# A change to a kernel

A Trainium2 kernel in raw Bass. Each change is traced through the code before it is run; then its result is given, and at the end why.

## The inputs

From the reference program:

~~~python
kernel_name = 'mk_gnn_preln_d4_gnn_r8_c96fd2'
~~~

The reference program's inputs, by name, type and shape:

~~~text
x: float32 [12500, 96]
src: int32 [200000]
dst: int32 [200000]
edge_attr_96: float32 [200000, 96]
L0_gnn_W0: float32 [2, 96, 96]
L0_gnn_b0: float32 [2, 96]
L0_gnn_W1: float32 [2, 96, 96]
L0_gnn_b1: float32 [2, 96]
L0_gnn_W2: float32 [2, 192, 96]
L0_gnn_b2: float32 [2, 96]
L1_gnn_W: float32 [96, 96]
L1_gnn_b: float32 [96]
L2_gnn_W1: float32 [96, 96]
L2_gnn_b1: float32 [96]
L2_gnn_W2: float32 [96, 96]
L2_gnn_b2: float32 [96]
L2_gnn_W3: float32 [96, 96]
L2_gnn_b3: float32 [96]
L3_gnn_Wm1: float32 [192, 96]
L3_gnn_bm1: float32 [96]
L3_gnn_Wm2: float32 [96, 96]
L3_gnn_bm2: float32 [96]
L3_gnn_Wu1: float32 [192, 96]
L3_gnn_bu1: float32 [96]
L3_gnn_Wu2: float32 [96, 96]
L3_gnn_bu2: float32 [96]
~~~

## The kernel

This version passes the check below. Parts that the changes do not touch are left out, as marked.

~~~python
from contextlib import ExitStack
import concourse.bass as bass
from concourse import mybir
F32 = mybir.dt.float32
I32 = mybir.dt.int32
I16 = mybir.dt.int16
BF16 = mybir.dt.bfloat16
FP8 = mybir.dt.float8e4
U8 = mybir.dt.uint8
ALU = mybir.AluOpType
ACT = mybir.ActivationFunctionType
AX = mybir.AxisListType.X
N, D = 12500, 96
E = 200000
NP, NJ = 125, 100
CH = 10
PAIRS = NJ // CH // 2
P = 128
TPG = 8
GE = P * TPG
GROUPS = -(-E // GE)
LAST = E - GE
# ... lines 23 to 52 stand in the diff
    with ctx:
        def sb(name, shape, dt=F32):
            return ctx.enter_context(nc.sbuf_tensor(name, shape, dt))
        def sem(name):
            return ctx.enter_context(nc.semaphore(name))
# ... lines 58 to 66 left out
        keys = dram("keys", (1, DT * P + 2 * P))
        amat = nc.dram_tensor("amat", (DB * P * NJ * WIN, 1), U8, kind="Internal").ap()
        amat_rows = amat.rearrange("(r n) a -> r (n a)", n=NJ * WIN)
        out_rows = out.rearrange("(p j) f -> p (j f)", j=NJ)
        AGG = sb("AGG", [D + 1, N + WIN])
# ... lines 72 to 78 stand in the diff
        CW = CH * D
        XC = work[:, 0:CW]
        SQ = work[:, CW:2 * CW]
        H = [work[:, (2 + k) * CW:(3 + k) * CW] for k in range(2)]
        SW = CH * NP
        AGS = [work[0:D + 1, 4 * CW + k * SW:4 * CW + (k + 1) * SW] for k in range(2)]
        HTS = [work[0:D + 1, 4 * CW + (2 + k) * SW:4 * CW + (3 + k) * SW] for k in range(2)]
        QB = G[:, :, :, :].rearrange("p k i f -> p (k i f)")[:, 0:CW]
# ... lines 87 to 93 stand in the diff
        OH = [work[:, k * TPG * WIN:(k + 1) * TPG * WIN].rearrange("p (i w) -> p i w", i=TPG) for k in range(2)]
        ATTR = [work[:, 2048 + k * TPG * D:2048 + (k + 1) * TPG * D] for k in range(2)]
        OHT = work[:, 3584:3584 + GE]
# ... lines 97 to 100 left out
        XTAB = work[:, 1600:1600 + 3 * GROUPS].rearrange("p (c g) -> p c g", c=3)
        XEQ = work[:, 2200:2200 + GROUPS]
        XM = work[:, 2400:2400 + GROUPS]
# ... lines 104 to 110 stand in the diff
        st = [small[:, c * 2 * CH:(c + 1) * 2 * CH] for c in range(4)]
        ident = sb("ident", [P, P])
        ones = sb("ones", [P, P])
        IOF = sb("IOF", [P, GROUPS])
# ... lines 115 to 137 left out
        C_ROW, CX_ROW, BASE_F, NE_ROW = (rowf[:, k * GROUPS:(k + 1) * GROUPS] for k in range(4))
        def wt(k, rows=D + 1, n=1):
# ... lines 140 to 149 left out
        PS = ctx.enter_context(nc.psum_tensor("PS", [P, 8, 512], F32))
# ... lines 151 to 154 left out
        s_const = sem("s_const")
# ... lines 156 to 179 left out
        n_ev = sem("n_ev")
# ... lines 181 to 201 left out
        e_msg = sem("e_msg")
# ... lines 203 to 209 stand in the diff
        s_addr = sem("s_addr")
        s_kb = [sem(f"s_kb{k}") for k in range(2)]
        s_cnt = sem("s_cnt")
        s_fill = sem("s_fill")
# ... lines 214 to 216 left out
        d_ld = [sem(f"d_ld{m}") for m in range(AC)]
        d_mm = sem("d_mm")
        d_cp = sem("d_cp")
        d_turn = sem("d_turn")
        d_add = sem("d_add")
# ... lines 222 to 225 left out
            sem(n) for n in ("x_ld", "x_turn", "x_oht", "x_q2e", "x_add", "x_pre", "x_rel", "x_out", "x_msg"))
# ... lines 227 to 232 stand in the diff
        NONE = "the tables are built on the chip from destinations in range"
        def cols(view, j0, n=CH):
            return view[:, 0:N].rearrange("f (p j) -> f j p", j=NJ)[:, bass.ds(j0, n), :]
# ... lines 236 to 241 left out
        def parts_of(c):
            rows = PARTS[0:NP, bass.ds(c * (CH * PW), CH * PW)].rearrange("p (j q) -> p j q", q=PW)
# ... lines 244 to 251 left out
        block = ctx.enter_context(nc.Block())
        ET = mybir.EngineType
        @block.sync
        def _(sp):
# ... lines 256 to 263 left out
            sp.dma_start(LAST_I[:, 0:GROUPS - 1], d2[:, :, GE - 1], allow_slow_non_contiguous=True).then_inc(s_rows, 16)
            first = (GROUPS - 1) * GE
# ... lines 266 to 269 left out
            for dst, name in ((MS, "src"), (MD, "dst")):
                sp.dma_start(dst[0:MR, :].bitcast(I32).rearrange("r (b e) -> r b e", b=MB),
                             t[name][0:DT * P].rearrange("(b r e) -> r b e", b=MB, e=P)).then_inc(s_m, 16)
# ... lines 273 to 290 left out
            for k, name in enumerate(("L2_gnn_b1", "L2_gnn_b2", "L2_gnn_b3")):
                sp.dma_start(b_l2[k], row(t[name]).to_broadcast([P, D])).then_inc(s_w, 16)
            stores = [0]
            def node_stores(phase):
                b, m = phase * NCH, 1 + (PHASES[phase] in ("l0b", "l1"))
                with sp.Fori(0, PAIRS) as i:
                    for k in range(2):
                        c = i * 2 + k
                        sp.wait_ge(n_h, c + (b + 1))
                        sp.dma_start(table_rows[:, bass.ds(c * CW, CW)], H[k][0:NP, :]).then_inc(s_store, 16)
                        if m == 2:
                            sp.dma_start(xres[:, bass.ds(c * CW, CW)], XL[k][0:NP, :]).then_inc(s_store, 16)
                        sp.wait_ge(s_store, c * (16 * m) + (stores[0] + m) * 16)
                        sp.sem_inc(n_st, 1)
# ... lines 305 to 311 stand in the diff
                         MF1[0:MR, :].rearrange("r (b e) -> r b e", b=MB)).then_inc(s_key, 16)
            sp.wait_ge(s_key, 48)
# ... lines 314 to 324 stand in the diff
                    sp.nop(nofuse=True)
                    sp.dma_start(AB[m], amat_rows[bass.ds(d * P, P), m * ACW:(m + 1) * ACW]
                                 ).then_inc(d_ld[m], 16)
            def scattered(d, groups=None):
                for k in range(FLY):
                    if groups is None:
                        sp.wait_ge(s_scat[k], d * (16 * 2 * TPG // FLY) + 16 * (AHEAD * TPG // FLY))
# ... lines 332 to 350 stand in the diff
                with sp.If(n_extra > 0):
                    sp.wait_ge(x_acc, 1 + EXTRA)
            sp.dma_start(degs, AGG[D:D + 1, 0:N]).then_inc(s_degd, 16)
            sp.wait_ge(s_degd, 16)
            sp.dma_start(DEG[0:NP, :], degs.rearrange("a (p j) -> (a p) j", j=NJ)).then_inc(s_degl, 16)
# ... lines 356 to 362 left out
            with sp.Fori(0, PAIRS) as i:
                for k in range(2):
                    c = i * 2 + k
                    sp.wait_ge(n_pqc, c + 3)
                    sp.dma_start(table_rows[:, bass.ds(c * CW, CW)], H[k][0:NP, :]).then_inc(s_store, 16)
                    sp.dma_start(q_rows[:, bass.ds(c * CW, CW)], QB[0:NP, :]).then_inc(s_store, 16)
                    sp.dma_start(xres[:, bass.ds(c * CW, CW)], XL[k][0:NP, :]).then_inc(s_store, 16)
# ... lines 370 to 372 left out
            sp.wait_ge(s_const, 1)
            sp.dma_start(qtable[N:N + WIN, :], QW[:, 1, :]).then_inc(s_x, 16)
# ... lines 375 to 377 left out
            def edge_loads(g, row, k):
# ... lines 379 to 381 left out
                sp.dma_start(QW[:, k, :], qtable[bass.ds(base, WIN), :]).then_inc(e_q[k], 16)
# ... lines 383 to 387 left out
            with sp.If(n_extra > 0):
                sp.wait_ge(e_acc, 2 + GROUPS)
                with sp.Fori(0, EXTRA) as j:
# ... lines 391 to 394 left out
                    sp.dma_start(QW[:, 0, :], qtable[bass.ds(base, WIN), :]).then_inc(x_ld, 16)
            with sp.Fori(0, PAIRS) as i:
                for k in range(2):
                    c = i * 2 + k
                    sp.wait_ge(n_h, c + (7 * NCH + 1))
                    sp.dma_start(out_rows[:, bass.ds(c * CW, CW)], H[k][0:NP, :]).then_inc(s_store, 16)
                    sp.wait_ge(s_store, c * 16 + (stores[0] + 1) * 16)
                    sp.sem_inc(n_st, 1)
        @block.gpsimd
        def _(pool):
            pool.memset(QW[:, :, :], 0.0).then_inc(s_const, 1)
# ... lines 406 to 420 stand in the diff
            pool.tensor_tensor(ADDR[:, :], MT[:, 0, :].bitcast(I32), MT[:, 1, :].bitcast(I32), ALU.add
# ... lines 422 to 424 left out
            def gather(k, i, done):
                pool.indirect_dma_start(G[:, k, i, 0:D], None, table,
                                        bass.IndirectOffsetOnAxis(ap=IDX[:, k, i:i + 1], axis=0)).then_inc(done, 16)
            def group(k, when, idx, done):
                pool.wait_ge(idx, when)
                pool.nop(nofuse=True)
                for i in range(TPG):
                    gather(k, i, done)
            def extras(a):
                with pool.If(n_extra > 0):
                    with pool.Fori(0, EXTRA) as j:
                        group(0, j + (a * EXTRA + 1), x_idx, x_rows[a // 4])
# ... lines 437 to 442 stand in the diff
                    pool.wait_ge(s_scat[n % FLY], 16 * ((e * TPG + n) // FLY))
                pool.indirect_dma_start(amat, bass.IndirectOffsetOnAxis(ap=ADDR[:, tile:tile + 1], axis=0),
                                        SVAL[:, tile:tile + 1], None).then_inc(s_scat[n % FLY], 16)
# ... lines 446 to 457 stand in the diff
                        group(k, i * 2 + (a * GROUPS + k + 1), a_idx, a_rows[a // 4][k])
                extras(a)
            def aggregation(a):
# ... lines 461 to 470 stand in the diff
                pool.wait_ge(n_st, 2 + 7 * NCH)
                pool.nop(nofuse=True)
# ... lines 473 to 479 left out
            def node(phase):
# ... lines 481 to 483 left out
                def load_x(c, k):
                    pool.wait_ge(n_st, c + (h0 + 1))
                    pool.nop(nofuse=True)
                    pool.dma_start(XL[k][0:NP, :], src[:, bass.ds(c * CW, CW)]).then_inc(n_xl[k], 16)
# ... lines 488 to 503 left out
                if phase and name != "fin":
                    with pool.If(fast > 0):
                        pool.wait_ge(d_add, 1 + phase * DB)
# ... lines 507 to 527 left out
        @block.scalar
        def _(act):
# ... lines 530 to 536 stand in the diff
                              ZERO.unsqueeze(1).to_broadcast([P, AC, ACW])).then_inc(s_zero, 16)
# ... lines 538 to 544 stand in the diff
                    with act.If(n_extra > 0):
                        act.wait_ge(x_acc, 1 + (a + 1) * EXTRA)
            def node(phase):
                name = PHASES[phase]
                stats = {"in": 1, "l0a": 1, "l0b": 2, "l1": 1, "l2a": 0, "l2b": 0, "l2c": 1}[name]
                turn = name in ("l1", "l2a", "l2b", "l2c")
# ... lines 551 to 567 left out
                def step(c, k):
# ... lines 569 to 583 left out
                    if turn:
# ... lines 585 to 595 left out
                        last.then_inc(n_ev, 1)
# ... lines 597 to 620 left out
            def index(g, k, when, used, done, first=0):
                act.wait_ge(used, when)
                act.nop(nofuse=True)
                act.activation(IDX[:, k, :], SRC[:, bass.ds(g * TPG + first * TPG, TPG)], ACT.Copy).then_inc(done, 1)
            def fill(e):
                act.wait_ge(s_cnt, e * TPG + 24)
# ... lines 627 to 635 stand in the diff
                        index(i * 2 + k, k, i * 2 + (a * GROUPS + k + 1), a_sum, a_idx)
            def copy_turned(when, turned, done):
# ... lines 638 to 640 left out
                last.then_inc(done, 1)
            def relu(v, pre, done):
                for b in range(2):
                    act.wait_ge(pre, v + (b + 1))
                    act.activation(RT[0:D, b * HE:(b + 1) * HE], PS[0:D, PRE_B[b], :], ACT.Relu,
                                   bias=bcols[:, 0:1]).then_inc(done, 1)
# ... lines 647 to 656 left out
            def extras(a):
                with act.If(n_extra > 0):
# ... lines 659 to 662 left out
                    with act.Fori(0, EXTRA) as j:
# ... lines 664 to 666 left out
                        act.activation(IDX[:, 0, :], SRC[:, bass.ds(g * TPG, TPG)], ACT.Copy).then_inc(x_idx, 1)
# ... lines 668 to 673 left out
            first_indices()
# ... lines 675 to 681 stand in the diff
            act.activation(DINV[0:NP, :], DEG[0:NP, :], ACT.Sqrt).then_inc(s_rt, 1)
# ... lines 683 to 704 left out
        def _(dve):
            dve.sem_inc(n_read, 2)
            dve.sem_inc(a_acc, 2)
            dve.memset(work[:, 5440:5440 + ACW // 4], 0.0).then_inc(s_zmem, 1)
# ... lines 709 to 713 left out
            def link(ins):
# ... lines 715 to 721 stand in the diff
            dve.wait_ge(s_edges, 64)
# ... lines 723 to 775 left out
            stt = dve.scalar_tensor_tensor
# ... lines 777 to 814 left out
            link(dve.tensor_tensor(ok, ok, none, ALU.mult))
            ends = md.rearrange("r (b e) -> r b e", e=P)
            link(dve.memset(col[:, 6:7], 0.0))
# ... lines 818 to 832 stand in the diff
            def node(phase):
# ... lines 834 to 837 left out
                turn = name in ("l1", "l2a", "l2b", "l2c")
# ... lines 839 to 841 left out
                def chunk(i, k):
# ... lines 843 to 848 left out
                    def stats(src, view):
# ... lines 850 to 857 left out
                        if view == 4:
                            dve.tensor_tensor(c4(XC), src, per_block(mean), ALU.add).then_inc(n_xc, 1)
                        else:
                            dve.tensor_tensor(c3(XC), src, per_block3(mean), ALU.add).then_inc(n_xc, 1)
                        dve.wait_ge(n_sq, v)
                        dve.reduce_sum(st[1][0:NP, 0:CH], c3(SQ), AX).then_inc(n_var, 1)
# ... lines 864 to 934 left out
            def accumulate(rows, base, sums):
                window = AGG[0:rows, bass.ds(base, WIN)]
# ... lines 937 to 950 left out
            def ready(a):
                dve.wait_ge(n_st, 2 + (a + 1) * NCH)
                dve.wait_ge(n_lo, 2 + (a + 1) * NCH)
                dve.wait_ge(n_tr, 2 + count["tr"])
                dve.wait_ge(n_ev, 1 + count["tr"])
                if a:
                    dve.wait_ge(n_cleared, {1: 1, 2: 2, 6: 3}.get(a, 2) * NCH)
            def make(g, k, when, used, done, first=0):
                dve.wait_ge(used, when)
                one_hot(OH[k], REL[:, bass.ds(g * TPG + first * TPG, TPG)]).then_inc(done, 1)
            def add(g, k, v, sums, accs, rows, net=False, first=0, dense=None):
                base = load(dve, ET.DVE, BASE_I[0:1, bass.ds(g + first, 1)], N - 1)
                dve.wait_ge(sums, v + 3)
                dve.wait_ge(accs, v + 2)
                if dense is not None:
                    dve.wait_ge(d_add, dense)
                accumulate(rows, base, EWIN if net else PS[0:rows, k, 0:WIN]).then_inc(accs, 1)
            def extras(a, rows, net=False):
                with dve.If(n_extra > 0):
                    with dve.Fori(0, EXTRA) as j:
# ... lines 971 to 977 left out
                        one_hot(OH[0], XREL[:, :]).then_inc(x_oh, 1)
# ... lines 979 to 982 left out
                            messages(0, j * 2, x_out, x_msg)
# ... lines 984 to 1040 stand in the diff
                with dve.Fori(0, GROUPS // 2 - 1) as i:
                    for k in range(2):
# ... lines 1043 to 1045 left out
                make(GROUPS - 1, 1, g0 + GROUPS, a_sum, a_oh)
                add(GROUPS - 2, 0, g0 + GROUPS - 2, a_sum, a_acc, rows)
# ... lines 1048 to 1080 stand in the diff
                    dve.wait_ge(e_rows[k], pair * (16 * TPG) + 16 * TPG)
                    hidden_sum(k, g * 2, e_q2e, e_add)
                def message(g, k, pair):
                    dve.wait_ge(e_attr[k], pair * 16 + 16)
# ... lines 1085 to 1100 left out
                add(GROUPS - 1, 1, GROUPS - 1, e_sum, e_acc, D, net=True)
# ... lines 1102 to 1108 stand in the diff
            assert steps[0] == COUNTED
# ... lines 1110 to 1112 left out
            link(dve.tensor_tensor(ok, ok, mdeg, ALU.mult))
            link(dve.tensor_copy(FAST[:, :], ok))
# ... lines 1115 to 1123 stand in the diff
            dve.wait_ge(s_degl, 16)
# ... lines 1125 to 1139 left out
        def _(pe):
            pe.sem_inc(n_out, 2)
# ... lines 1142 to 1148 stand in the diff
            pe.wait_ge(s_dv, SETUP_EXTRA)
# ... lines 1150 to 1167 left out
            count = {"tr": 0, "uns": 0}
            def node(phase):
                name = PHASES[phase] if phase < 7 else "fin"
                q0, h0, tr0, uns0 = (phase - 1) * NCH, phase * NCH, count["tr"], count["uns"]
                turn = name in ("l1", "l2a", "l2b", "l2c")
# ... lines 1173 to 1213 left out
                def turned(c, k):
                    pe.wait_ge(n_h, c + (h0 + 1))
                    pe.wait_ge(n_ev, c + (tr0 + 1))
# ... lines 1217 to 1222 left out
                    if name == "l2c":
                        pe.wait_ge(n_ev, c + (tr0 + 2))
# ... lines 1225 to 1238 left out
                else:
# ... lines 1240 to 1245 left out
                    turned(NCH - 2, 0)
# ... lines 1247 to 1255 stand in the diff
                for i in range(TPG):
                    last = pe.transpose(PS[:, TURN_B[i // 4], (i % 4) * P:(i % 4 + 1) * P], OH[k][:, i, :],
                                        ident[:, :])
                last.then_inc(done, 1)
            def q_to_edges(k, done):
                for i in range(TPG):
                    last = pe.matmul(PS[:, Q_B[i // 4], (i % 4) * D:(i % 4 + 1) * D], OHT[:, i * P:(i + 1) * P],
                                     QW[:, k, :], start=True, stop=True)
                    if i % 4 == 3:
                        last.then_inc(done, 1)
            def turn_hidden(v, added, done):
                for i in range(TPG):
                    if i % 4 == 0:
                        pe.wait_ge(added, v + (i // 4 + 1))
                    last = pe.transpose(PS[0:D, PRE_B[i // 4], (i % 4) * P:(i % 4 + 1) * P], PRE[:, i, :],
                                        ident[:, :])
                    if i % 4 == 3:
                        last.then_inc(done, 1)
            def edge_out(v, rel, done):
                for b in range(2):
# ... lines 1276 to 1279 left out
                    last.then_inc(done, 1)
            def message_sums(k, v, msg, done):
# ... lines 1282 to 1285 left out
                last.then_inc(done, 1)
            def group(k, v, landed, rows_sem, oh, sums, accs, rows):
                pe.wait_ge(oh, v + 1)
                pe.wait_ge(rows_sem, landed)
                pe.wait_ge(accs, v + 1)
                window_sums(k, rows, sums)
            def all_groups(a, rows):
# ... lines 1293 to 1296 left out
                with pe.If(n_extra > 0):
                    pe.wait_ge(a_acc, 2 + (a + 1) * GROUPS)
                    with pe.Fori(0, EXTRA) as j:
                        pe.wait_ge(x_oh, j + (a * EXTRA + 1))
# ... lines 1301 to 1357 stand in the diff
                    pe.wait_ge(e_q[k], pair * 16 + 16)
                    q_to_edges(k, e_q2e)
                def group(g, k, pair, last=False):
                    turn_hidden(g * 2, e_add, e_pre)
                    if not last:
                        pe.wait_ge(e_oh, g + 2)
                        turn_one_hots(1 - k, e_turn)
                    pe.wait_ge(e_acc, g + 2)
                    edge_out(g * 2, e_rel, e_out)
                    if not last:
                        q_part(g + 1, 1 - k, pair + k)
                    message_sums(k, g * 2, e_msg, e_sum)
# ... lines 1370 to 1424 left out
~~~

## The check

Each version is built for the chip and then run in the instruction-level simulator with its race detector on. The run must end, and the outputs must be finite and agree with the reference within bounds. A version can fail by a data race, a semaphore race, a deadlock, NaN or inf, wrong values, a read of memory that it has not written, or a refusal by the build. The simulator fills memory that was never written with NaN and refuses most reads of bytes that still belong to an earlier tile.

## Change 1, to the kernel above

~~~diff
--- before.py
+++ after.py
@@ -23,30 +23,34 @@
 MASKED = (GROUPS * GE - E) // TPG
 WIN = 128
 EXTRA = (N - 1) // WIN
-DG = GROUPS // 2
+DB = 55
+DG = 108
+GG = GROUPS - DG
 DT = DG * TPG
-DB = 50
-MB, MR = 7, DT // 7
+TURNS, SLOTS, SIDE = 11, 8, 5
+MB, MR = 8, DT // 8
 AC = 5
 ACW = NJ // AC * WIN
 KW = GE + 2 * P
 FAR = -1.0e6
 EPS = 1e-5
 MULT_MAX = 16.0
-PAIRED = DG // 2
 SETUP_ROWS = 11
 SETUP_EXTRA = SETUP_ROWS + 4 + 16 + 4
 SETUP_TURNED = SETUP_EXTRA + 3
 SETUP_KEYS = SETUP_TURNED + 6 + 1 + 4
 SETUP_PLACES = SETUP_KEYS + 16
 SETUP_ADDR = SETUP_PLACES + 9
-SETUP_DONE = SETUP_ADDR + 7 + 4 + 2 + 3
+SETUP_DONE = SETUP_ADDR + 7 + 4 + 2 + 3 + 1
 COUNTED = SETUP_DONE + 2
 DEGREES = COUNTED + 4 + 3
 AHEAD = 3
 FLY = 4
 ORDER = (1, 3, 5, 7, 0, 2, 4, 6)
-LAG = 2
+SHARE = [range(25 * k // SLOTS, 25 * (k + 1) // SLOTS) for k in range(SLOTS)]
+PLACE = 4
+LEAD = 5
+COUNTS = (2, 1, 1, 1, 2, 1, 1, 1)
 PW = 3 * D + 2
 def build(nc, t, out):
     ctx = ExitStack()
@@ -72,7 +76,7 @@
         PARTS = sb("PARTS", [P, NJ * PW], BF16)
         SRC = sb("SRC", [P, GROUPS * TPG], I32)
         REL = sb("REL", [P, GROUPS * TPG])
-        G = sb("G", [P, 2, TPG, D + 1])
+        G = sb("G", [P, PLACE, TPG, D + 1])
         IDX = sb("IDX", [P, 2, TPG], I32)
         QW = sb("QW", [P, 2, D])
         work = sb("work", [P, 11720])
@@ -87,7 +91,7 @@
         R1 = work[:, 8840:9800]
         XL = [work[:, 9800 + k * CW:9800 + (k + 1) * CW] for k in range(2)]
         AB = [work[:, 2048 + k * ACW // 4:2048 + (k + 1) * ACW // 4].bitcast(U8) for k in range(AC)]
-        DSB = work[:, 11400:11400 + D + 1]
+        DSB = [work[:, 11400 + k * (D + 1):11400 + (k + 1) * (D + 1)] for k in range(3)]
         KB = [work[:, 8840 + k * KW:8840 + (k + 1) * KW] for k in range(2)]
         JUNK = work[:, 5248:5248 + 3 * P // 2].bitcast(BF16)
         ZERO = work[:, 5440:5440 + ACW // 4].bitcast(U8)
@@ -104,7 +108,8 @@
         XD = work[:, 2600:2600 + 4 * P].rearrange("p (c k) -> p c k", c=4)
         WR = work[:, 4 * CW:4 * CW + 11 * D].rearrange("p (c f) -> p c f", c=11)
         WTR = work[:, 4 * CW + 11 * D:4 * CW + 11 * D + 4 * P].rearrange("p (c k) -> p c k", c=4)
-        MS, MD, MF0, MF1, MF2, MF3 = (work[:, 6300 + k * MB * P:6300 + (k + 1) * MB * P] for k in range(6))
+        MD, MF0, MF1, MF2 = (work[:, 6300 + k * MB * P:6300 + (k + 1) * MB * P] for k in range(4))
+        MS, MF3 = (PARTS[:, 2 * k * MB * P:2 * (k + 1) * MB * P].bitcast(F32) for k in range(2))
         MT = work[:, 2048:2048 + 2 * DT].rearrange("p (c t) -> p c t", c=2)
         IOI = work[:, 3200:3200 + GROUPS + 1].bitcast(I32)
         small = sb("small", [P, 2 * CH * 4])
@@ -203,7 +208,7 @@
         e_oh, e_sum, e_acc = (sem(n) for n in ("e_oh", "e_sum", "e_acc"))
         e_rows = [sem(f"e_rows{k}") for k in range(2)]
         f_oh, f_sum, f_acc = (sem(n) for n in ("f_oh", "f_sum", "f_acc"))
-        f_rows = [sem(f"f_rows{k}") for k in range(2)]
+        f_rows = [sem(f"f_rows{k}") for k in range(PLACE)]
         s_zero = sem("s_zero")
         s_m = sem("s_m")
         s_key = sem("s_key")
@@ -227,6 +232,7 @@
         TURN_B, Q_B, PRE_B, OUT_B = (0, 4), (2, 3), (5, 6), (1, 7)
         EWIN = PS[0:D, OUT_B[0], 4 * D:4 * D + WIN]
         PLACES = PS[:, 7, 4 * D:4 * D + WIN]
+        DENSE_B, DENSE_T = (2, 3, 2, 3, 5), (0, 1, 0, 1, 2)
         HE = GE // 2
         PHASES = ["in", "l0a", "l0b", "l1", "l2a", "l2b", "l2c"]
         NCH = NJ // CH
@@ -305,7 +311,7 @@
                 stores[0] += m * NCH
             sp.sem_inc(n_st, 2)
             sp.wait_ge(s_dv, SETUP_KEYS)
-            sp.wait_ge(s_const, 12)
+            sp.wait_ge(s_const, 11)
             for at in (0, P + DT * P):
                 sp.dma_start(keys[:, at:at + P], mones[:, :]).then_inc(s_key, 16)
             sp.dma_start(keys[0, P:P + DT * P].rearrange("(b r e) -> r b e", b=MB, e=P),
@@ -314,11 +320,10 @@
             node_stores(0)
             sp.wait_ge(s_ready, 1)
             n_extra = load(sp, ET.SP, NX[0:1, 0:1], EXTRA)
-            def load_keys(i):
-                for k in range(2):
-                    sp.wait_ge(s_cnt, i * 16 + (8 * k + 8))
-                    sp.dma_start(KB[k], keys[:, bass.ds((i * 2 + k) * GE, KW)].to_broadcast([P, KW])
-                                 ).then_inc(s_kb[k], 16)
+            def load_keys(pair, k):
+                sp.wait_ge(s_cnt, pair * 16 + (8 * k + 8))
+                sp.dma_start(KB[k], keys[:, bass.ds((pair * 2 + k) * GE, KW)].to_broadcast([P, KW])
+                             ).then_inc(s_kb[k], 16)
             def load_block(d, b0):
                 for m in range(AC):
                     sp.wait_ge(d_mm, d * AC + (b0 * AC + m + 1))
@@ -332,19 +337,24 @@
                     else:
                         sp.wait_ge(s_scat[k], 16 * (groups * TPG // FLY))
             sp.wait_ge(n_lo, 2 + NCH)
-            for i in range(LAG):
-                load_keys(i)
-            with sp.Fori(0, PAIRED - LAG) as d:
-                load_keys(d + LAG)
+            for e in range(7):
+                load_keys(e // 2, e % 2)
+            whole = (DG - 8) // 2
+            with sp.Fori(0, whole) as d:
+                load_keys(d + 3, 1)
+                load_keys(d + 4, 0)
                 scattered(d)
                 load_block(d, 0)
-            for d in range(PAIRED - LAG, DB):
+            for d in range(whole, DB):
+                for e in (2 * d + 7, 2 * d + 8):
+                    if e < DG:
+                        load_keys(e // 2, e % 2)
                 scattered(d, min(2 * d + AHEAD, DG))
                 load_block(d, 0)
             sp.wait_ge(s_fast, 1)
             fast = load(sp, ET.SP, FAST[0:1, 0:1], 1)
             with sp.If(fast > 0):
-                sp.wait_ge(f_acc, 2 + DG)
+                sp.wait_ge(f_acc, 2 + GG)
                 sp.wait_ge(d_add, 1 + DB)
             with sp.Else():
                 sp.wait_ge(a_acc, 2 + GROUPS)
@@ -406,15 +416,14 @@
             pool.memset(AGG[:, :], 0.0).then_inc(s_const, 1)
             pool.memset(G[:, :, :, D:D + 1], 1.0).then_inc(s_const, 1)
             pool.memset(mones[:, :], -1.0).then_inc(s_const, 1)
-            pool.memset(PARTS[0:NP, :].rearrange("p (j q) -> p j q", q=PW)[:, :, 3 * D:PW], 1.0).then_inc(s_const, 1)
-            pool.wait_ge(s_const, 5)
+            pool.wait_ge(s_const, 4)
             pool.memset(ones[:, :], 1.0).then_inc(s_const, 1)
             pool.memset(epsc[:, :], EPS).then_inc(s_const, 1)
             pool.memset(zcol[:, :], 0.0).then_inc(s_const, 1)
             pool.iota(IOI[:, 0:GROUPS], pattern=[[1, GROUPS]], base=0, channel_multiplier=0).then_inc(s_const, 1)
             pool.iota(IOI[:, GROUPS:GROUPS + 1], pattern=[[1, 1]], base=0, channel_multiplier=1).then_inc(s_const, 1)
             pool.memset(ident[:, :], 0.0).then_inc(s_const, 1)
-            pool.wait_ge(s_const, 11)
+            pool.wait_ge(s_const, 10)
             pool.affine_select(out=ident[:, :], in_=ident[:, :], compare_op=ALU.not_equal, fill=1.0,
                                base=0, pattern=[[-1, P]], channel_multiplier=1).then_inc(s_const, 1)
             pool.wait_ge(s_dv, SETUP_ADDR)
@@ -437,6 +446,10 @@
             def gather_tile(k, tile, i, done):
                 pool.indirect_dma_start(G[:, k, i, 0:D], None, table,
                                         bass.IndirectOffsetOnAxis(ap=SRC[:, tile:tile + 1], axis=0)).then_inc(done, 16)
+            def rows_of(a, g, i):
+                if i == 0 and a * GG + g > 1:
+                    pool.wait_ge(f_sum, a * GG + g - 1)
+                gather_tile(g % PLACE, (DG + g) * TPG + i, i, f_rows[g % PLACE])
             def scatter(e, n):
                 tile = e * TPG + ORDER[n]
                 if e or n >= FLY:
@@ -446,12 +459,15 @@
             def first_aggregation():
                 pool.wait_ge(n_st, 2 + NCH)
                 pool.wait_ge(s_zero, 16 * DB)
-                for g in range(DG):
-                    pool.wait_ge(s_fill, g + 1)
-                    pool.wait_ge(f_sum, g + 1)
-                    for n in range(TPG):
-                        scatter(g, n)
-                        gather_tile(g % 2, (DG + g) * TPG + n, n, f_rows[g % 2])
+                done = 0
+                for s in range(DT):
+                    if s % TPG == 0:
+                        pool.wait_ge(s_fill, s // TPG + 1)
+                    scatter(s // TPG, s % TPG)
+                    upto = (s + 1) * GG // DG
+                    for m in range(done, upto):
+                        rows_of(0, m // TPG, m % TPG)
+                    done = upto
             def all_groups(a):
                 with pool.Fori(0, GROUPS // 2) as i:
                     for k in range(2):
@@ -461,10 +477,9 @@
                 pool.wait_ge(n_st, 2 + (a + 1) * NCH)
                 pool.nop(nofuse=True)
                 with pool.If(fast > 0):
-                    for g in range(DG):
-                        pool.wait_ge(f_sum, a * DG + g + 1)
-                        for n in range(TPG):
-                            gather_tile(g % 2, (DG + g) * TPG + n, n, f_rows[g % 2])
+                    for g in range(GG):
+                        for i in range(TPG):
+                            rows_of(a, g, i)
                 with pool.Else():
                     all_groups(a)
             def edge_network():
@@ -530,7 +545,7 @@
             act.sem_inc(n_ev, 1)
             act.sem_inc(n_rel, 1)
             act.sem_inc(n_hts, 1)
-            act.wait_ge(s_const, 12)
+            act.wait_ge(s_const, 11)
             act.wait_ge(s_zmem, 1)
             with act.Fori(0, DB) as d:
                 act.dma_start(amat_rows[bass.ds(d * P, P), :].rearrange("p (m n) -> p m n", m=AC),
@@ -538,7 +553,7 @@
             count = {"xc": 0, "ev": 0, "uns": 0}
             def aggregated(a):
                 with act.If(fast > 0):
-                    act.wait_ge(f_acc, 2 + (a + 1) * DG)
+                    act.wait_ge(f_acc, 2 + (a + 1) * GG)
                     act.wait_ge(d_add, 1 + (a + 1) * DB)
                 with act.Else():
                     act.wait_ge(a_acc, 2 + (a + 1) * GROUPS)
@@ -627,9 +642,8 @@
                 act.activation(SVAL[:, e * TPG:(e + 1) * TPG].bitcast(FP8), MULT[:, e * TPG:(e + 1) * TPG], ACT.Copy,
                                saturate=False).then_inc(s_fill, 1)
             def first_indices():
-                for i in range(PAIRED):
-                    for k in range(2):
-                        fill(i * 2 + k)
+                for e in range(DG):
+                    fill(e)
             def indices(a):
                 with act.Fori(0, GROUPS // 2) as i:
                     for k in range(2):
@@ -675,7 +689,7 @@
             act.wait_ge(s_fast, 1)
             fast = load(act, ET.Activation, FAST[0:1, 0:1], 1)
             with act.If(fast == 0):
-                act.wait_ge(f_sum, 2 + DG)
+                act.wait_ge(f_sum, 2 + GG)
                 indices(0)
                 extras(0)
             act.wait_ge(s_dv, DEGREES)
@@ -715,7 +729,7 @@
                 steps[0] += 1
                 ins.then_inc(s_dv, 1)
                 dve.wait_ge(s_dv, steps[0])
-            dve.wait_ge(s_const, 12)
+            dve.wait_ge(s_const, 11)
             link(dve.tensor_copy(IOF[:, :], IOI[:, 0:GROUPS]))
             link(dve.tensor_copy(PLACES, IOI[:, 0:WIN]))
             link(dve.tensor_copy(PCOL[:, :], IOI[:, GROUPS:GROUPS + 1]))
@@ -818,15 +832,17 @@
             link(dve.tensor_tensor(f3[:, 0:MB], ends[:, :, 0], ends[:, :, P - 1], ALU.is_equal))
             link(dve.reduce_max(col[0:MR, 6:7], f3[:, 0:MB], AX))
             in_time = okrow[:, 5:6]
-            link(stt(out=NE_ROW[:, 0:PAIRED - 1], in0=IOF[0:1, 0:PAIRED - 1], scalar=-float(WIN),
-                     in1=BASE_F[:, AHEAD:AHEAD + 2 * (PAIRED - 1):2], op0=ALU.mult, op1=ALU.add))
-            link(dve.tensor_reduce(in_time, NE_ROW[:, 0:PAIRED - 1], AX, ALU.min))
+            ends_n = (DG - AHEAD + 1) // 2
+            link(stt(out=NE_ROW[:, 0:ends_n], in0=IOF[0:1, 0:ends_n], scalar=-float(WIN),
+                     in1=BASE_F[:, AHEAD:AHEAD + 2 * ends_n:2], op0=ALU.mult, op1=ALU.add))
+            link(dve.tensor_reduce(in_time, NE_ROW[:, 0:ends_n], AX, ALU.min))
             link(dve.tensor_scalar(in_time, in_time, float(WIN), None, ALU.is_ge))
             link(dve.tensor_tensor(ok, ok, in_time, ALU.mult))
             dve.wait_ge(s_addr, 1)
             dve.wait_ge(s_key, 48)
             for k in range(2):
                 link(dve.memset(HTS[k][D:D + 1, :], 1.0))
+            link(dve.memset(PARTS[0:NP, :].rearrange("p (j q) -> p j q", q=PW)[:, :, 3 * D:PW], 1.0))
             dve.sem_inc(s_ready, 1)
             assert steps[0] == SETUP_DONE
             count = {"chain": 0, "xc": 0, "tr": 0, "xl": 0}
@@ -984,57 +1000,76 @@
                         dve.wait_ge(x_sum, v)
                         accumulate(rows, base, EWIN if net else PS[0:rows, 0, 0:WIN]).then_inc(x_acc, 1)
                     dve.wait_ge(x_acc, (a + 1) * EXTRA + 1)
-            def sum_parts(d, b0, degrees=False):
-                dve.wait_ge(d_mm, d * AC + (b0 + 2) * AC)
-                if not isinstance(d, int) or d + b0:
-                    dve.wait_ge(d_turn, d + b0)
-                last = dve.tensor_reduce(DSB[:, 0:D], PS[:, 2, 0:3 * D].rearrange("p (m f) -> p f m", m=3), AX, ALU.add)
-                if degrees:
-                    last = dve.tensor_copy(DSB[:, D:D + 1], PS[:, 2, 3 * D:3 * D + 1])
-                last.then_inc(d_cp, 1)
-            def first_aggregation():
-                def values(i, k):
-                    dve.wait_ge(s_kb[k], i * 16 + 16)
+            def beside(a):
+                first = a == 0
+                rows = D + 1 if first else D
+                g0, b0, off = a * GG, a * DB, -1 if first else 0
+                def values(pair, k):
+                    dve.wait_ge(s_kb[k], pair * 16 + 16)
                     for n in range(TPG):
-                        tile = i * (2 * TPG) + (k * TPG + n)
+                        tile = pair * (2 * TPG) + (k * TPG + n)
                         dve.wait_ge(s_cnt, tile + 2 * TPG)
                         dve.tensor_scalar(JUNK, KB[k][:, n * P:(n + 3) * P], KEYC[:, bass.ds(tile, 1)], None,
                                           ALU.is_equal, ALU.add, accum_out=MULT[:, bass.ds(tile, 1)]).then_inc(s_cnt, 1)
-                def add_block(d, v):
-                    block_cols = AGG[0:D + 1, bass.ds(d * WIN, WIN)]
-                    dve.wait_ge(d_turn, d + 1)
-                    dve.wait_ge(f_acc, v + 2)
-                    dve.wait_ge(d_add, d + 1)
-                    dve.tensor_tensor(block_cols, block_cols, PS[0:D + 1, 3, 0:WIN], ALU.add).then_inc(d_add, 1)
-                def pair(i, block=True, ahead=1, later=True):
-                    g = i * 2
-                    if ahead:
-                        values(i + 1, 0)
-                    add(g, 0, g, f_sum, f_acc, D + 1, first=DG, dense=i - LAG if block else 1)
-                    if ahead:
-                        make(g + 2, 0, g + 3, f_sum, f_oh, first=DG)
-                    if block:
-                        add_block(i - LAG - 1, g + 1)
-                    if ahead:
-                        values(i + 1, 1)
-                    add(g + 1, 1, g + 1, f_sum, f_acc, D + 1, first=DG, dense=i - LAG + 1 if block else 1)
-                    if ahead:
-                        make(g + 3, 1, g + 4, f_sum, f_oh, first=DG)
-                    if later:
-                        sum_parts(i - LAG, 0, True)
-                ready(0)
+                def sum_parts(d, b):
+                    bank, tile = DENSE_B[b], DSB[DENSE_T[b]]
+                    dve.wait_ge(d_mm, d * AC + (b0 + 2) * AC)
+                    last = dve.tensor_reduce(tile[:, 0:D], PS[:, bank, 0:3 * D].rearrange("p (m f) -> p f m", m=3), AX,
+                                             ALU.add)
+                    if first:
+                        last = dve.tensor_copy(tile[:, D:D + 1], PS[:, bank, 3 * D:3 * D + 1])
+                    last.then_inc(d_cp, 1)
+                def add_block(d, windows):
+                    block_cols = AGG[0:rows, bass.ds(d * WIN, WIN)]
+                    dve.wait_ge(d_turn, d + (b0 + 1))
+                    dve.wait_ge(f_acc, windows + (g0 + 2))
+                    dve.wait_ge(d_add, d + (b0 + 1))
+                    dve.tensor_tensor(block_cols, block_cols, PS[0:rows, 4, 0:WIN], ALU.add).then_inc(d_add, 1)
+                def window(i, s, blocks, more):
+                    g = i * SLOTS + s
+                    add(g, s % 2, g + g0, f_sum, f_acc, rows, first=DG, dense=blocks + (b0 + 1))
+                    if more:
+                        make(g + 2, s % 2, g + (g0 + 3), f_sum, f_oh, first=DG)
+                def turn(i, start=False, last=False):
+                    added = i * SIDE + (off - 1) if not start else 0
+                    from_b = -off if start else 0
+                    e = LEAD
+                    for s in range(SLOTS):
+                        more = not (last and s > SLOTS - 3)
+                        if first:
+                            for _ in range(COUNTS[s]):
+                                if not last or i * 2 * SIDE + e < DG:
+                                    values(i * SIDE + e // 2, e % 2)
+                                e += 1
+                            window(i, s, added, more)
+                        for q in SHARE[s]:
+                            b, m = divmod(q, AC)
+                            d = i * SIDE + (b + off)
+                            if b < from_b:
+                                continue
+                            if m == 1 and not (start and b == from_b):
+                                add_block(d - 1, i * SLOTS + (s + first))
+                                added = added + 1
+                            if m == AC - 1:
+                                sum_parts(d, b)
+                        if not first:
+                            window(i, s, added, more)
+                ready(a)
                 for k in range(2):
-                    values(0, k)
-                    make(k, k, k + 1, f_sum, f_oh, first=DG)
-                for i in range(LAG + 1):
-                    pair(i, block=False, later=i == LAG)
-                with dve.Fori(LAG + 1, PAIRED - 1) as i:
-                    pair(i)
-                pair(PAIRED - 1, ahead=0)
-                add_block(PAIRED - LAG - 1, DG)
-                for d in range(PAIRED - LAG, DB):
-                    sum_parts(d, 0, True)
-                    add_block(d, DG)
+                    if first:
+                        values(0, k)
+                    make(k, k, g0 + k + 1, f_sum, f_oh, first=DG)
+                if first:
+                    for e in range(2, LEAD):
+                        values(e // 2, e % 2)
+                turn(0, start=True)
+                with dve.Fori(1, TURNS - 1) as i:
+                    turn(i)
+                turn(TURNS - 1, last=True)
+                if first:
+                    add_block(DB - 2, GG)
+                    sum_parts(DB - 1, 0)
+                add_block(DB - 1, GG)
             def all_groups(a, rows):
                 g0 = a * GROUPS
                 make(0, 0, g0 + 1, a_sum, a_oh)
@@ -1048,33 +1083,10 @@
                 add(GROUPS - 1, 1, g0 + GROUPS - 1, a_sum, a_acc, rows)
                 extras(a, rows)
             def aggregation(a):
-                ready(a)
                 with dve.If(fast > 0):
-                    g0, b0 = a * DG, a * DB
-                    def add_block(d, v):
-                        block_cols = AGG[0:D, bass.ds(d * WIN, WIN)]
-                        dve.wait_ge(d_turn, d + (b0 + 1))
-                        dve.wait_ge(f_acc, v + 2)
-                        dve.wait_ge(d_add, d + (b0 + 1))
-                        dve.tensor_tensor(block_cols, block_cols, PS[0:D, 3, 0:WIN], ALU.add).then_inc(d_add, 1)
-                    def pair(i, last=False):
-                        g = i * 2
-                        add(g, 0, g + g0, f_sum, f_acc, D, first=DG, dense=i + (b0 + 1))
-                        if not last:
-                            make(g + 2, 0, g + (g0 + 3), f_sum, f_oh, first=DG)
-                        add_block(i, g + (g0 + 1))
-                        add(g + 1, 1, g + (g0 + 1), f_sum, f_acc, D, first=DG, dense=i + (b0 + 2))
-                        if not last:
-                            make(g + 3, 1, g + (g0 + 4), f_sum, f_oh, first=DG)
-                        sum_parts(i + 1, b0)
-                    make(0, 0, g0 + 1, f_sum, f_oh, first=DG)
-                    make(1, 1, g0 + 2, f_sum, f_oh, first=DG)
-                    sum_parts(0, b0)
-                    with dve.Fori(0, DG // 2 - 1) as i:
-                        pair(i)
-                    pair(DG // 2 - 1, last=True)
-                    add_block(DB - 1, g0 + DG)
+                    beside(a)
                 with dve.Else():
+                    ready(a)
                     all_groups(a, D)
             def edge_network():
                 def hidden(g, k, pair):
@@ -1102,7 +1114,7 @@
                 extras(6, D, net=True)
             node(0)
             n_extra = load(dve, ET.DVE, NX[0:1, 0:1], EXTRA)
-            first_aggregation()
+            beside(0)
             dve.wait_ge(s_cnt, DT + 2 * TPG)
             link(dve.reduce_max(col[:, 5:6], MULT[:, :], AX))
             link(stt(out=col[:, 5:6], in0=col[:, 6:7], scalar=2.0 * MULT_MAX, in1=col[:, 5:6], op0=ALU.mult, op1=ALU.max))
@@ -1115,9 +1127,9 @@
             dve.sem_inc(s_fast, 1)
             fast = load(dve, ET.DVE, FAST[0:1, 0:1], 1)
             with dve.If(fast == 0):
-                dve.wait_ge(f_acc, 2 + DG)
+                dve.wait_ge(f_acc, 2 + GG)
                 dve.wait_ge(d_add, 1 + DB)
-                dve.wait_ge(f_sum, 2 + DG)
+                dve.wait_ge(f_sum, 2 + GG)
                 dve.memset(AGG[:, :], 0.0).then_inc(a_clear, 1)
                 dve.wait_ge(a_clear, 1)
                 all_groups(0, D + 1)
@@ -1142,7 +1154,7 @@
             pe.sem_inc(n_tr, 2)
             for s, v in ((a_sum, 2), (e_sum, 2), (f_sum, 2), (d_mm, AC)):
                 pe.sem_inc(s, v)
-            pe.wait_ge(s_const, 12)
+            pe.wait_ge(s_const, 11)
             pe.wait_ge(s_dv, SETUP_ROWS)
             pe.matmul(PS[:, 0, 0:2 * GROUPS], ones[0:1, :], rowf[:, 0:2 * GROUPS], start=True, stop=True)
             pe.matmul(PS[:, 1, 0:GROUPS], ones[0:1, :], BASE_F, start=True, stop=True).then_inc(s_pe, 1)
@@ -1247,9 +1259,10 @@
                     turned(NCH - 1, 1)
                 count["tr"] += turn * NCH
                 count["uns"] += NCH * (name in ("l0a", "l0b", "fin"))
-            def window_sums(k, rows, done):
+            def window_sums(k, rows, done, place=None):
+                place = k if place is None else place
                 for i in range(TPG):
-                    last = pe.matmul(PS[0:rows, k, 0:WIN], G[:, k, i, 0:rows], OH[k][:, i, :],
+                    last = pe.matmul(PS[0:rows, k, 0:WIN], G[:, place, i, 0:rows], OH[k][:, i, :],
                                      start=(i == 0), stop=(i == TPG - 1))
                 last.then_inc(done, 1)
             def turn_one_hots(k, done):
@@ -1301,57 +1314,60 @@
                         pe.wait_ge(x_rows[a // 4], j * (16 * TPG) + (a % 4 * EXTRA + 1) * 16 * TPG)
                         window_sums(0, rows, x_sum)
             def with_dense(a):
-                g0, b0 = a * DG, a * DB
+                g0, b0 = a * GG, a * DB
                 first = a == 0
+                off = -1 if first else 0
                 rows, width = (D + 1, 3 * D + 1) if first else (D, 3 * D)
-                def gathered(i, k):
-                    group(k, i * 2 + (g0 + k), i * (16 * TPG) + (g0 // 2 + 1) * 16 * TPG, f_rows[k], f_oh, f_sum,
-                          f_acc, rows)
-                def dense(d, pieces, later=True):
-                    for m in pieces:
-                        pe.wait_ge(d_ld[m], d * 16 + (b0 + 1) * 16)
-                        if m == 0 and later:
-                            pe.wait_ge(d_cp, d + b0)
-                        pe.nop(nofuse=True)
-                        for jj in range(NJ // AC):
-                            j = m * (NJ // AC) + jj
-                            last = pe.matmul(PS[:, 2, 0:width], AB[m][0:NP, jj * WIN:(jj + 1) * WIN].bitcast(FP8),
-                                             PARTS[0:NP, j * PW:j * PW + width], start=(j == 0),
-                                             stop=(j == NJ - 1))
-                        last.then_inc(d_mm, 1)
-                def turn_sums(d):
+                per_place = GG // PLACE
+                def gathered(i, s):
+                    v = i * SLOTS + (g0 + s)
+                    pe.wait_ge(f_oh, v + 1)
+                    pe.wait_ge(f_rows[s % PLACE], i * (SLOTS // PLACE * 16 * TPG) + (
+                        a * per_place + s // PLACE + 1) * 16 * TPG)
+                    pe.wait_ge(f_acc, v + 1)
+                    window_sums(s % 2, rows, f_sum, place=s % PLACE)
+                def piece(d, b, m):
+                    pe.wait_ge(d_ld[m], d * 16 + (b0 + 1) * 16)
+                    if m == 0 and not (isinstance(d, int) and d + b0 < 2):
+                        pe.wait_ge(d_cp, d + (b0 - 1))
+                    pe.nop(nofuse=True)
+                    for jj in range(NJ // AC):
+                        j = m * (NJ // AC) + jj
+                        last = pe.matmul(PS[:, DENSE_B[b], 0:width], AB[m][0:NP, jj * WIN:(jj + 1) * WIN].bitcast(FP8),
+                                         PARTS[0:NP, j * PW:j * PW + width], start=(j == 0), stop=(j == NJ - 1))
+                    last.then_inc(d_mm, 1)
+                def turn_sums(d, b):
                     pe.wait_ge(d_cp, d + (b0 + 1))
                     pe.wait_ge(d_add, d + (b0 + 1))
-                    pe.transpose(PS[0:rows, 3, 0:WIN], DSB[:, 0:rows], ident[:, :]).then_inc(d_turn, 1)
+                    pe.transpose(PS[0:rows, 4, 0:WIN], DSB[DENSE_T[b]][:, 0:rows], ident[:, :]).then_inc(d_turn, 1)
+                def turn(i, start=False):
+                    from_b = -off if start else 0
+                    for s in range(SLOTS):
+                        if first:
+                            gathered(i, s)
+                        for q in SHARE[s]:
+                            b, m = divmod(q, AC)
+                            d = i * SIDE + (b + off)
+                            if b < from_b:
+                                continue
+                            if m == 1 and not (start and b == from_b):
+                                turn_sums(d - 1, (b - 1) % SIDE)
+                            piece(d, b, m)
+                        if not first:
+                            gathered(i, s)
                 pe.wait_ge(n_lo, 2 + (a + 1) * NCH)
                 pe.wait_ge(n_read, 2 + a * NCH)
+                pe.wait_ge(n_ev, 1 + count["tr"])
+                turn(0, start=True)
+                with pe.Fori(1, TURNS) as i:
+                    turn(i)
                 if first:
-                    for i in range(LAG):
-                        for k in range(2):
-                            gathered(i, k)
-                    gathered(LAG, 0)
-                    dense(0, range(3), later=False)
-                    gathered(LAG, 1)
-                    dense(0, range(3, AC))
-                    with pe.Fori(LAG + 1, PAIRED) as i:
-                        gathered(i, 0)
-                        turn_sums(i - LAG - 1)
-                        dense(i - LAG, range(3))
-                        gathered(i, 1)
-                        dense(i - LAG, range(3, AC))
-                    for d in range(PAIRED - LAG, DB):
-                        turn_sums(d - 1)
-                        dense(d, range(AC))
-                    turn_sums(DB - 1)
-                    return
-                dense(0, range(AC), later=False)
-                with pe.Fori(0, DG // 2) as i:
-                    gathered(i, 0)
-                    turn_sums(i)
-                    dense(i + 1, range(3))
-                    gathered(i, 1)
-                    dense(i + 1, range(3, AC))
-                turn_sums(DB - 1)
+                    for m in range(AC):
+                        if m == 1:
+                            turn_sums(DB - 2, SIDE - 1)
+                        piece(DB - 1, 0, m)
+                turn_sums(DB - 1, 0 if first else SIDE - 1)
+                pe.wait_ge(d_add, 1 + b0 + DB)
             def edge_network():
                 def q_part(g, k, pair):
                     pe.wait_ge(e_oht, g + 1)
~~~

### Trace

1. Hunks in order.
- Constants: DB 50→55, DG 98→108, GG=196-108=88, DT=864, MB/MR=8/108, TURNS 11, SLOTS 8, SIDE 5, SHARE, PLACE 4, LEAD 5, SETUP_DONE +1.
- SBUF: G has four places, DSB three tiles, MS and MF3 move into PARTS. f_rows has four semaphores. Dense banks are (2,3,2,3,5), with the turned sum in bank 4.
- SP: key loads run singly and seven ahead; the block loop is `whole`=50, then 50..54.
- Pool: PARTS memset removed (s_const 12→11), `rows_of`, interleaved scatters and gathers.
- ACT: GG counts, `fill(e)` over DG.
- DVE: in_time slice, PARTS memset, `beside`.
- PE: `window_sums(place)`, new `with_dense`, waits on n_ev and final d_add.

2. Work layout. KB ends at 8840+2*1280=11400; DSB spans 11400..11691, under 11720. MD, MF0..2 end at 6300+4096=10396. MT ends at 2048+1728=3776, below WR at 3840; IOI at 3200 was already inside the old MT (3616) and is copied to IOF by the first link. MS is PARTS bf16 0..2048 as 1024 fp32, MF3 the next 1024; both fit 29000 bf16. QB needs 960 of G's 3104 words.

3. Is PARTS written by two parties during setup? The Pool memset is gone, and the ones columns are now set by a linked DVE memset at the end of setup, on 125 partitions, before s_ready and DVE's node(0). PE reads them after `pe.wait_ge(n_lo, 2 + (a + 1) * NCH)`, downstream of DVE's node work. The setup lines using MS and MF3 are mostly left out; the memset follows the s_addr and s_key waits. Nothing printed contradicts it.

4. s_const. QW, AGG, G, mones make 4; six more make 10; affine_select makes 11. The waits 4, 10, 11 agree. Link count: the in_time block keeps its number, the memset adds one, SETUP_DONE adds one.

5. in_time. ends_n=(108-3+1)//2=53, slice 3:109:2 gives 53 bases, indices 3..107. Block 52 is loaded after min(107,108)=107 groups, so group 107 must start at or above 53*128: i=52 tests exactly that. Block 53 waits for all 108.

6. Key loads. `load_keys` for e waits s_cnt ≥ 8e+8. DVE's test for tile 0 at 16 means the count starts at 16, so this is values(e-2) finished. Prologue e=0..6; trip d gives 2d+7 and 2d+8; d=49 gives 105, 106; d=50 gives 107 and skips 108. Last slice: 107*1024+1280=110848, exactly DT*P+2*P.

7. Can SP and DVE wait on each other? values(e) for e=2d+7 or 2d+8 needs load_block(d-1), hence PE finished with block d-2, and scattered(d-1). SHARE starts at 0,3,6,9,12,15,18,21, so DVE sums fall at q=4,9,14,19,24 in slots 1,3,4,6,7. Turn i:
- slot 0 takes e=10i+5 and 10i+6, needing block 5i-3: summed last turn.
- slot 1 takes 10i+7, needing 5i-2: summed last turn.
- slot 3 takes 10i+9, needing 5i-1: summed in slot 1.
- slot 4 takes 10i+10 and 10i+11, needing 5i: summed in slot 3.
- slot 6 takes 10i+13, needing 5i+1: summed in slot 4.
For i=0, e=9 needs only load_block(0), which passes on the initial d_mm=5. Last turn: 105, 106, 107 only. The other way, block d needs SP past values(2d+6): PE's piece q=20 before window slot 7 needs 10i+12, and DVE has done 10i+14 by then. No cycle.

8. Pool between scatters and gathers. Before scatter count 8(2d+3), about (16d+23)*88/108 rows are issued. At d=52 the row group is at most 87, which waits f_sum ≥ 86, meaning window 83 done. PE reaches block 52 (turn 10, b=3, slot 5) after window 85. Conversely window 80 needs rows 648, about 796 scatters, 100 groups; DVE has counted 5+100+2=107 before it. Window 87 needs all 108, and they are done. This closes.

9. G reuse. `pool.wait_ge(f_sum, a * GG + g - 1)` with 2 initial means window g-4 is done; place is g%4. f_rows: group 8i+s is use 2i+s//4 of its place; PE waits 256i+(22a+s//4+1)*128. The next use starts only after that group was consumed, so increments of two groups never mix. Ones columns of all four places are memset.

10. Dense banks and tiles, a=0. Block d=5i+b-1. `piece` m=0 waits d_cp ≥ d-1, so block d-2 is summed. Bank 2 repeats at distance 2 (b=0,2) or 3, bank 3 likewise, bank 5 at 5: each summed before rewrite. DSB tiles repeat at least two apart; sum_parts(d) at m=4 follows add_block(d-1) at m=1, which waited d_turn. Bank 4: turn_sums waits d_add ≥ d+1, the previous block added. At q=11 PE needs sum(5i), which DVE does at q=9 before its add at q=11. The Trainium skill says two engines in one bank and quadrant at once raise a collision; each pair here is separated. `start` clears a bank's bits, and no other group is open in it.

11. Ends. First pass: turns give blocks 0..53; PE does 54 with turn_sums(53, 4) at m=1, needing sum 53 (q=24) and add 52 (q=21), both done; DVE then adds 53, sums 54, adds 54. The final PE wait is 1+55. Later passes: off=0, d=5i+b reaches 54, closed by turn_sums(54,4).

12. DVE counts. Turn i starts with 5i-2 blocks added (first) or 5i-1 (later), matching `i * SIDE + (off - 1)`. add_block's window count is s+1 or s, matching whether the window precedes. make(g+2) waits f_sum g+g0+3, window g done; windows 86 and 87 make nothing. BASE_I index tops at 195. f_acc, f_sum targets use 2+GG throughout. For a≥1, PE's slot needs one-hots made two slots before: present.

13. Node boundaries. Banks 4 and 5 are new to this phase; PE now waits `n_ev, 1 + count["tr"]` as DVE's ready does, and at the end d_add. DSB lies on XL[1]; Pool's wait on d_add 1+phase*DB covers the enlarged DB, though its place beside load_x is left out.

14. Space. G grows 6208 bytes, the DT-sized tables about 1 KiB. The total cannot be formed, since many allocations are left out. The setup transposes for MB=8 (4*108=432 columns per bank would fit) and the register handling of `load`, now in eight-slot bodies, are left out too.

15. Weighing. No printed line yields a fault. The riskiest new access is PE writing banks 2, 3 and 5 ahead of DVE's sums, closed by `pe.wait_ge(d_cp, d + (b0 - 1))`; the riskiest schedule, keys against blocks, closes by step 7. What remains is unseen: setup with eight row blocks, space, and registers. The forecast is a pass.

Verdict before the run: it passes the check (chance of passing: 77 in 100).

### Result

The version passed the check. It also gave the right result on a Trainium2 chip.

## Why change 1 passed

A near version failed with a data race:

~~~text
PsumBankConflict: PSUM bank conflict (core 0): DVE READ(PS) and the earlier PE WRITE(PS) both use PSUM bank 4, partitions 0-31, and nothing orders them: the earlier instruction is PE instruction #13066 and engine DVE is only synchronized with PE instructions through #13054.
Prior Instruction I-36584 :  PE Matmult out=[dt.float32@PS_set+2423:[[4096, 96], [1, 125]]] in=[dt.bfloat16@identb_set:[[128, 125], [1, 125]], dt.bfloat16@PARTS_set:R[PE_tmp_36582][[29000, 125], [1, 96]]] start_tensor_calc=False stop_tensor_calc=True tile_size=(128, 128) tile_position=(0, 0) 
[cut]
~~~

From that version to this one:

~~~diff
--- before.py
+++ after.py
@@ -1368,4 +1368,5 @@
                         piece(DB - 1, 0, m)
                 turn_sums(DB - 1, 0 if first else SIDE - 1)
+                pe.wait_ge(d_add, 1 + b0 + DB)
             def edge_network():
                 def q_part(g, k, pair):
~~~

The place most easily broken is the end of each dense pass. PE's last dense instruction, `turn_sums(DB - 1, ...)`, leaves the final turned sum in bank 4. DVE reads it in `add_block(DB - 1, GG)` through `PS[0:rows, 4, 0:WIN]`. PE then leaves the pass and starts node work.

The near version lacked only `pe.wait_ge(d_add, 1 + b0 + DB)`. Its message names a PE matmul reading PARTS against an identity and writing at element 2423 of PS. Since 2423 = 4*512 + 375, that is bank 4. The conflicting DVE read is likely the last `add_block`, because the message prints no operands for it. DVE was synchronized with PE only through #13054, likely the last turn, while the write is #13066. The columns differ (375 on, against 0 to 127), but the message's rule is bank and partitions, and the Trainium skill's PSUM page also says disjoint columns of one bank and quadrant collide.

`d_add` starts at 1 by the code's offsets and rises once per block. The value 1 + b0 + DB therefore means that all 55 blocks of this pass are added, so the bank 4 reads are over before node matmuls start. Inside a pass, `pe.wait_ge(d_add, d + (b0 + 1))` and `pe.wait_ge(d_cp, d + (b0 - 1))` do the same work. The near version was not run on a chip.

The trace in hindsight. The forecast was right. 

The decisive line appears only in passing: step 1 lists a "final d_add" wait, step 11 records "The final PE wait is 1+55" and step 13 "at the end d_add". None of them says that it keeps node matmuls off bank 4 while DVE reads the last turned sum. Step 15 ranked banks 2, 3 and 5 as the riskiest, while the near run broke in bank 4. Steps 7 to 12 recount correctly and close the loops inside a pass.

Steps 3, 13 and 14 leaned on left-out lines, and "about 1 KiB" in step 14 is a guess. The pass settles for this build and input the doubts about space, registers and setup with eight row blocks.

To carry over. When a phase's accumulator or turn buffer moves to another PSUM bank, check the last read by the other engine against PE's first write to that bank in the next phase. Judge by bank and quadrant, even where the columns are disjoint.
